# A change to a kernel

A Trainium2 kernel in raw Bass. Each change is traced through the code before it is run; then its result is given, and at the end why.

## The inputs

The reference program's inputs, by name, type and shape:

~~~text
x: float32 [16, 128, 256]
ctx_1024: float32 [16, 128, 256]
L0_attn_Wk: float32 [256, 256]
L0_attn_Wv: float32 [256, 256]
L0_attn_Wo: float32 [256, 256]
L0_attn_freqs: float32 [256]
L0_ffn_router_w: float32 [8, 256]
L0_ffn_up_proj: float32 [8, 256, 512]
L0_ffn_down_proj: float32 [8, 256, 256]
~~~

## The kernel

This version passes the check below. Parts that the changes do not touch are left out, as marked.

~~~python
from contextlib import ExitStack
import numpy as np
import concourse.bass as bass
from concourse import mybir
ALU = mybir.AluOpType
ACT = mybir.ActivationFunctionType
AX_X = mybir.AxisListType.X
F32 = mybir.dt.float32
F32R = mybir.dt.float32r
F16 = mybir.dt.float16
I32 = mybir.dt.int32
P = 128
B, T, D = 16, 128, 256
KC = D // P
PAIRS = B // 2
E, DH = 8, 256
TOPK = 2
N = B * T
TILES = (N * TOPK + E * (P - 1)) // P
# ... lines 20 to 23 left out
ROUND = 12582912.0
TWO_PI = 2.0 * np.pi
TURN_HI = 6.28125
TURN_MID = float(np.float32(np.round((TWO_PI - TURN_HI) * 2.0 ** 21) / 2.0 ** 21))
TURN_LO = float(np.float32(TWO_PI - TURN_HI - TURN_MID))
SIN_MAX = 3.1415925
EB, LB = 10, 6
# ... lines 31 to 39 stand in the diff
C_NEG = C_CODE + TOPK * B
C_END = C_NEG + TOPK * B
H_STRICT, H_ONES, H_ROW = 0, P, 2 * P
H_END = 3 * P
W_UP, W_DOWN = 0, KC * 2 * DH
W_END = W_DOWN + KC * D
# ... lines 46 to 52 stand in the diff
def shape_constants():
    i = np.arange(P)
# ... lines 55 to 72 left out
def decoder_block(nc, x, xT, ctxt, ctxT, wvT, woT, freq, routerT, weights, consts, halves, out):
    with ExitStack() as scope:
        def sb(name, shape, dt=F32):
            return scope.enter_context(nc.sbuf_tensor(name, shape, dt))
# ... lines 77 to 80 left out
        const = sb("const", [P, C_END])
# ... lines 82 to 86 left out
        angle = sb("angle", [P, 2, D])
        turns = sb("turns", [P, 2, D])
# ... lines 89 to 101 stand in the diff
            return space[:, taken[0] - words:taken[0]].bitcast(dt)
        work = space[:, 0:8 * 2 * D].rearrange("p (a b n) -> p a b n", a=4, b=2)
# ... lines 104 to 107 left out
        back = sb("back", [P, 2, 2, D])
# ... lines 109 to 136 left out
        st3 = sb("st3", [P, PAIRS, 2, 6])
        mv3 = sb("mv3", [P, PAIRS, 2, 2])
        sd3 = sb("sd3", [P, PAIRS, 2])
        rs3 = sb("rs3", [P, PAIRS, 2])
        shift3 = sb("shift3", [P, PAIRS, 2])
        shift1, shift2 = sb("shift1", [P, 2]), sb("shift2", [P, 2])
        eps3 = sb("eps3", [P, 1])
        half = sb("half", [P, H_END], F16)
# ... lines 145 to 152 left out
        pick = sb("pick", [P, TOPK * B, E])
# ... lines 154 to 161 left out
        need = sb("need", [P, E])
        upto = [sb(f"upto{n}", [P, 2 * E]) for n in range(4)]
        placed = sb("placed", [P, TOPK * B, E])
        rank = sb("rank", [P, TOPK * B])
        tile_in = sb("tile_in", [P, TOPK * B])
        tile_from = sb("tile_from", [P, TOPK * B])
        part = sb("part", [P, TOPK * B])
        tile_no = sb("tile_no", [P, TOPK * B])
        row_no = sb("row_no", [P, TOPK * B])
        beyond = sb("beyond", [P, NE])
# ... lines 172 to 181 stand in the diff
        tile_is_l = part_of_space(TOPK * B * LT // 2, F16).rearrange("p (n r) -> p n r", r=LT)
        code = sb("code", [P, TILES])
        coded = sb("coded", [P, TILES])
# ... lines 185 to 191 stand in the diff
        expert_idx = sb("expert_idx", [P, TILES], I32)
        xs_hi, xs_lo, hid_hi, hid_lo = ([parts[:, RING * n + s, :, :] for s in range(RING)] for n in range(4))
# ... lines 194 to 200 left out
        p_c = ps("p_c", [P, 2, 2, D])
        p_y = ps("p_y", [P, 2, D])
        p_t = ps("p_t", [P, 2, KC, T])
        p_s = ps("p_s", [P, 2 * D])
        p_a = ps("p_a", [P, 2, D])
# ... lines 206 to 209 left out
        r2_7 = [p_c[:, 1, 0, :], p_v[:, 0, :]]
        plog_7 = p_c[:, 0, 0, 0:2 * E].rearrange("p (q e) -> p q e", q=2)
        scores = p_s[:, 0:2 * T].rearrange("p (q s) -> p q s", q=2)
        rowsum = p_r[:, 0:2]
        plog = p_r[:, 64:64 + 2 * E].rearrange("p (q e) -> p q e", q=2)
# ... lines 215 to 223 stand in the diff
        p_down = [p_s[:, 0:D], p_a[:, 0, :], p_r[:, 0:D]]
        rs3_again = p_a[:, 1, 0:2 * PAIRS].rearrange("p (j q) -> p j q", q=2)
        tri = const[:, C_TRI:C_TRI + P]
        ident = const[:, C_IDENT:C_IDENT + P]
        decay = const[:, C_DECAY:C_DECAY + P].rearrange("p (a s) -> p a s", a=1).to_broadcast([P, 2, T])
# ... lines 229 to 233 left out
        gate_ok, row_no_ok, row_hot2_ok = sem("gate_ok"), sem("row_no_ok"), sem("row_hot2_ok")
        off_ok, row_hot3_ok, tile_is_ok = sem("off_ok"), sem("row_hot3_ok"), sem("tile_is_ok")
        second_ok, first_row_ok, rank_ok = sem("second_ok"), sem("first_row_ok"), sem("rank_ok")
        route, shift_ok, exp_ok, chosen_ok, place_ok = (sem(n) for n in (
            "route", "shift_ok", "exp_ok", "chosen_ok", "place_ok"))
        row_hot_ok, tile_hot_ok, inv_ok, index_ok, x2_saved = (sem(n) for n in (
            "row_hot_ok", "tile_hot_ok", "inv_ok", "index_ok", "x2_saved"))
        xs_ok = [sem(f"xs_ok{s}") for s in range(HELD)]
# ... lines 242 to 246 left out
        put_ok = [sem(f"put_ok{s}") for s in range(HELD)]
        y_back = [sem(f"y_back{j}") for j in range(PAIRS)]
        gates_saved, gate_at_ok = sem("gates_saved"), sem("gate_at_ok")
        r3_ok, st3_ok, mv3_ok, sd3_ok, rs3_ok, shift3_ok, res_ok, res2_ok = (sem(n) for n in (
            "r3_ok", "st3_ok", "mv3_ok", "sd3_ok", "rs3_ok", "shift3_ok", "res_ok", "res2_ok"))
        out_ok = sem("out_ok")
# ... lines 253 to 260 left out
        clear_ok = sem("clear_ok")
# ... lines 262 to 275 left out
        def pipeline(engine, step, first=-1):
# ... lines 277 to 291 left out
        def _(sp):
            def flat(v):
# ... lines 294 to 328 left out
            sp.dma_start(const[:], consts).then_inc(const_in, 16)
# ... lines 330 to 332 left out
            sp.dma_start(half[:], halves).then_inc(half_in, 16)
# ... lines 334 to 336 left out
            for q in range(2):
                sp.dma_start(gate_rows[:, EB // 2:, q, :], freqs[:, 0:TOPK * LB // 2].rearrange("p (j c) -> p j c", c=TOPK)).then_inc(
# ... lines 339 to 347 left out
            def store_gates(first, end):
                for q in range(2):
                    sp.dma_start(gate_rows[:, first // 2:end // 2, q, :],
                                 gate_pair[:].rearrange("p (j q) c -> p j q c", q=2)[:, first // 2:end // 2, q, :]).then_inc(
                                     gates_saved, 16)
            sp.wait_ge(gate_ok, 2)
            store_gates(0, EB)
            for s in range(2):
                sp.wait_ge(x2_out[s], 64)
            sp.sem_inc(x2_saved, 1)
# ... lines 358 to 371 stand in the diff
                    sp.wait_ge(res2_ok, j - BY_DVE + 1)
                    sp.dma_start(out[j][:, D:], res[:, j, 1, :]).then_inc(out_ok, 16)
            sp.wait_ge(out_ok, 16 * (2 * PAIRS - BY_DVE))
        @block.tensor
        def _(pe):
# ... lines 377 to 389 left out
            def step(i, s, has):
# ... lines 391 to 412 left out
                if has(1):
                    first = not has(0)
# ... lines 415 to 554 left out
            def above(place, b, new):
                return nc.tensor.matmul(place, half[:, H_ONES:H_ONES + P],
                                        chosen[:, b:b + 1, :].to_broadcast([P, place.shape[1], E]),
                                        start=new, stop=True, skip_group_check=True)
# ... lines 559 to 590 left out
            for c in range(TOPK):
                names = range(c * EB, (c + 1) * EB)
                for n in names:
                    if n in ACT_EARLY:
                        pe.wait_ge(row_hot3_ok, ACT_EARLY.index(n) + 1)
                    elif n in POOL_EARLY:
                        pe.wait_ge(row_hot2_ok, POOL_EARLY.index(n) + 1)
                    else:
                        pe.wait_ge(row_hot_ok, DVE_EARLY.index(n) + 1)
                    if n == 0:
                        pe.wait_ge(logits_ok, 8)
                    last = nc.tensor.matmul(inv_e[c], row_hot[:, n, :], tile_is_e[:, n, :],
                                            start=(n == names[0]), stop=(n == names[-1]))
            last.then_inc(inv_ok, 1)
# ... lines 605 to 612 stand in the diff
            def split_product(dst, lhs_hi, lhs_lo, col, width, start):
                n = 0
# ... lines 615 to 627 left out
            def tile(k, at, has):
# ... lines 629 to 642 left out
                if has(0):
# ... lines 644 to 647 left out
                    if k == 2:
                        pe.wait_ge(rank_ok, 2)
# ... lines 650 to 657 left out
                if has(-2):
# ... lines 659 to 662 left out
                    if k == 2:
                        pe.wait_ge(rank_ok, 2)
                    if k == LATE_INVERSE:
                        pe.wait_ge(tile_is_ok, 3)
                        for c in range(TOPK):
                            names = [*range(c * EB, (c + 1) * EB), *range(NE + c * LB, NE + (c + 1) * LB)]
# ... lines 669 to 676 stand in the diff
                        pe.wait_ge(gather_ok, 2)
                    split_product(p_down[s], hid_hi[s], hid_lo[s], W_DOWN, D, down_at).then_inc(down_ok, 1)
            tile_pipeline(tile)
        @block.vector
# ... lines 681 to 686 stand in the diff
            count = [0]
# ... lines 688 to 700 left out
            def arguments(h):
# ... lines 702 to 706 left out
                nc.vector.tensor_scalar(angle[:, h, :], t, SIN_MAX, -SIN_MAX, ALU.min, ALU.max).then_inc(sine_ok, 1)
# ... lines 708 to 714 left out
            def statistics(j, src, st, mv, r_ok, st_ok, mv_ok):
                dve.wait_ge(r_ok, j + 1)
                for q in range(2):
                    nc.vector.bn_stats(st[:, q, :], src[:, q, :]).then_inc(st_ok, 1)
                dve.wait_ge(st_ok, 2 * j + 2)
                dve.sem_inc(carried, 1)
                for q in range(2):
                    nc.vector.bn_aggr(mv[:, q, :], st[:, q, :]).then_inc(mv_ok, 1)
# ... lines 723 to 742 left out
            def note(name, ins):
                links[0] += 1
                noted[name] = links[0]
                ins.then_inc(route, 1)
            def after_op(name):
                dve.wait_ge(route, noted[name])
            def select(g, c, part):
                first, end = (0, EB) if g == 0 else (EB, B)
# ... lines 751 to 777 left out
            def gates(first, end, part):
                b = slice(first, end)
                if part == 0:
                    dve.wait_ge(exp_ok, 1 if first == 0 else 2)
                    note("tsum", nc.vector.tensor_tensor(tsum[:, b], expd[:, 0, b], expd[:, 1, b], ALU.add))
                elif part == 1:
                    note("gdiff", nc.vector.tensor_tensor(gdiff[:, b], expd[:, 1, b], expd[:, 0, b], ALU.subtract))
                elif part == 2:
                    after_op("tsum")
                    note("tinv", nc.vector.reciprocal(tinv[:, b], tsum[:, b]))
                elif part == 3:
                    after_op("gdiff")
                    after_op("tinv")
                    nc.vector.scalar_tensor_tensor(gate_pair[:, b, 1], gdiff[:, b], 2.0, tinv[:, b], ALU.mult, ALU.mult).then_inc(gate_ok, 1)
                else:
                    after_op("tinv")
                    nc.vector.scalar_tensor_tensor(gate_pair[:, b, 0], expd[:, 0, b], 2.0, tinv[:, b], ALU.mult, ALU.mult).then_inc(gate_ok, 1)
            def make_row(n):
                nc.vector.tensor_scalar(row_hot[:, n, :], half[:, H_ROW:H_ROW + P], row_no[:, n:n + 1],
                                        const[:, C_CODE + n:C_CODE + n + 1], ALU.is_equal, ALU.mult).then_inc(row_hot_ok, 1)
            def running(n):
                by = 2 ** n
                after_op("upto")
                note("upto", nc.vector.tensor_tensor(upto[n + 1][:, E:], upto[n][:, E:], upto[n][:, E - by:2 * E - by], ALU.add))
# ... lines 802 to 845 left out
            def offset(shift, mv, rs, shift_ok):
# ... lines 847 to 885 left out
            nc.vector.reciprocal(vinv[:], vmax[:]).then_inc(vinv_ok, 1)
# ... lines 887 to 889 left out
            nc.vector.reciprocal(rs2[:], sd2[:]).then_inc(rs2_ok, 1)
# ... lines 891 to 903 left out
            nc.vector.reciprocal(vinv[:], vmax[:]).then_inc(vinv_ok, 1)
# ... lines 905 to 908 left out
            dve.wait_ge(c_ok[1], 64)
# ... lines 910 to 916 stand in the diff
            root(sd2, rs2, sd2_ok, rs2_ok, 6)
            offset(shift2, mv2, rs2, shift2_ok)
            shift_by_top(0, EB)
# ... lines 920 to 930 left out
            note("tile_in", nc.vector.tensor_scalar(tile_in[:, 0:NE], part[:, 0:NE], ROUND, -ROUND, ALU.add, ALU.add))
            after_op("tile_in")
            nc.vector.scalar_tensor_tensor(row_no[:, 0:NE], tile_in[:, 0:NE], -float(P), rank[:, 0:NE],
                                           ALU.mult, ALU.add).then_inc(row_no_ok, 1)
# ... lines 935 to 937 left out
            nc.vector.tensor_scalar(need[:], place_e[:, EB, :], -HALF, 1.0 / P, ALU.add, ALU.mult).then_inc(rank_ok, 1)
            dve.wait_ge(rank_ok, 1)
            note("upto", nc.vector.tensor_scalar(upto[0][:, E:], need[:], ROUND, -ROUND, ALU.add, ALU.add))
            running(0)
            dve.wait_ge(row_no_ok, 1)
# ... lines 943 to 961 left out
            note("tile_from", nc.vector.tensor_tensor(tile_from[:, 0:NE], ends[:, 0, :], tile_in[:, 0:NE], ALU.add))
            after_op("tile_from")
            note("beyond", nc.vector.tensor_tensor(beyond[:], tile_from[:, 0:NE], ends[:, 1, :], ALU.is_ge))
            after_op("beyond")
            note("tile_no", nc.vector.scalar_tensor_tensor(tile_no[:, 0:NE], beyond[:], HIDE, tile_from[:, 0:NE], ALU.mult, ALU.add))
            after_op("tile_no")
# ... lines 968 to 971 left out
            note("past", nc.vector.tensor_tensor(past[:, 0:ET, :], const[:, C_ROW:C_ROW + ET].unsqueeze(2).to_broadcast([P, ET, E]),
                                                 caps[:, 1:2, :].to_broadcast([P, ET, E]), ALU.is_ge))
            select(1, 0, 0)
            after_op("past")
            note("expert", nc.vector.tensor_reduce(expert[:, 0:ET], past[:, 0:ET, :], AX_X, ALU.add))
            select(1, 0, 1)
            after_op("expert")
            nc.vector.tensor_scalar(expert_idx[:, 0:ET], expert[:, 0:ET], float(E - 1), float(W_END), ALU.min, ALU.mult).then_inc(
                index_ok, 1)
            select(1, 0, 2)
            def numbers(inv, tiles):
                note("code", nc.vector.tensor_copy(code[:, tiles], inv[0]))
                after_op("code")
                nc.vector.tensor_tensor(gather_idx[:, tiles], inv[1], code[:, tiles], ALU.add).then_inc(gather_ok, 1)
            def targets(inv, tiles, part_no):
                if part_no == 0:
                    note("coded", nc.vector.tensor_tensor(coded[:, tiles], inv[1], code[:, tiles], ALU.add))
                    nc.vector.tensor_scalar(second[:, tiles], inv[1], 0.0, None, ALU.is_gt).then_inc(second_ok, 1)
                elif part_no == 1:
                    after_op("coded")
                    dve.wait_ge(second_ok, 1 if tiles.start == 0 else 2)
# ... lines 993 to 1006 left out
            shift_by_top(EB, B)
# ... lines 1008 to 1010 left out
                targets(inv_e, early, part_no)
# ... lines 1012 to 1089 stand in the diff
                    dve.wait_ge(xhi_ok, k + 2)
                    nc.vector.tensor_tensor(xs_lo[s], p_xt, xs_hi[s].bitcast(F32), ALU.subtract).then_inc(xlo_ok, 1)
# ... lines 1092 to 1098 left out
                if has(-1):
                    s, _ = at(-1)
                    dve.wait_ge(hhi_ok, k)
                    nc.vector.tensor_tensor(hid_lo[s], p_ht, hid_hi[s].bitcast(F32), ALU.subtract).then_inc(hlo_ok, 1)
                if has(-2):
                    row = xs[(k - 2) % HELD][:, 0:D]
                    dve.wait_ge(down_ok, k - 1)
                    dve.wait_ge(gate_at_ok, k - 1)
                    nc.vector.scalar_tensor_tensor(row, p_down[at(-2)[0]], gate_at[:, k - 2:k - 1], row,
# ... lines 1108 to 1133 stand in the diff
            act.wait_ge(eps_ok, 2)
            nc.scalar.activation(unused[:], eps[:], ACT.Sin)
            act.wait_ge(wv_in, 16)
            nc.scalar.activation(wv_hi, wv[:], ACT.Copy).then_inc(wvhi_ok, 1)
            for h in range(2):
# ... lines 1139 to 1142 left out
                nc.scalar.activation(rotor[:, h, 1, :], angle[:, h, :], ACT.Sin).then_inc(rotor_ok, 1)
                act.wait_ge(cosine_ok, h + 1)
                nc.scalar.activation(rotor[:, h, 0, :], rem[:, h, :], ACT.Sin).then_inc(rotor_ok, 1)
            def step(i, s, has):
                if has(-1):
                    act.wait_ge(mv1_ok, 2 * i)
                    nc.scalar.activation(sd1[:], mv1[:, :, 1], ACT.Sqrt, bias=eps[:]).then_inc(sd1_ok, 1)
                    act.wait_ge(t1_ok, i)
                    nc.scalar.activation(x1T[:], p_t[:], ACT.Copy).then_inc(x1T_ok, 1)
                if has(-2):
                    act.wait_ge(mv2_ok, 2 * i - 2)
                    nc.scalar.activation(sd2[:], mv2[:, :, 1], ACT.Sqrt, bias=eps[:]).then_inc(sd2_ok, 1)
                if has(-1):
                    act.wait_ge(sum_ok, i)
                    nc.scalar.activation(vabs[:], rowsum, ACT.Abs).then_inc(vabs_ok, 1)
# ... lines 1158 to 1184 left out
            nc.scalar.activation(vabs[:], rowsum, ACT.Abs).then_inc(vabs_ok, 1)
            act.wait_ge(mv2_ok, 12)
            nc.scalar.activation(sd2[:], mv2[:, :, 1], ACT.Sqrt, bias=eps[:]).then_inc(sd2_ok, 1)
# ... lines 1188 to 1195 left out
            nc.scalar.activation(vabs[:], rowsum, ACT.Abs).then_inc(vabs_ok, 1)
# ... lines 1197 to 1201 left out
            nc.scalar.activation(cs[:, 0, :], c_in[1][:, 0, :], ACT.Copy, scale=vinv[:, 0:1]).then_inc(cs_ok, 1)
            act.wait_ge(mv2_ok, 14)
            nc.scalar.activation(sd2[:], mv2[:, :, 1], ACT.Sqrt, bias=eps[:]).then_inc(sd2_ok, 1)
# ... lines 1205 to 1211 left out
            nc.scalar.activation(sd1[:], mv1[:, :, 1], ACT.Sqrt, bias=eps[:]).then_inc(sd1_ok, 1)
# ... lines 1213 to 1216 left out
            normalised(1, x2[1], r2_7[1], rs1, shift1).then_inc(x2b_ok, 1)
            nc.scalar.activation(unused[:], eps[:], ACT.Exp)
# ... lines 1219 to 1229 stand in the diff
                    distance(ACT_EARLY[place + 1], place + 1)
                make_row(ACT_EARLY[place], place)
            act.wait_ge(half_in, 16)
            act.wait_ge(row_no_ok, 1)
            distance(ACT_EARLY[0], 0)
            early_row(0)
            act.wait_ge(shift_ok, 1)
            nc.scalar.activation(expd[:, :, 0:EB], shifted[:, :, 0:EB], ACT.Exp).then_inc(exp_ok, 1)
# ... lines 1238 to 1245 left out
            nc.scalar.activation(expd[:, :, EB:], shifted[:, :, EB:], ACT.Exp).then_inc(exp_ok, 1)
            nc.scalar.activation(unused[:], eps[:], ACT.Silu)
            def tile(k, at, has):
                if has(1):
# ... lines 1250 to 1252 left out
                    gates = xs[(k + 1) % HELD][:, D:ROW]
                    if k == -1 or k + 1 == ET:
                        act.wait_ge(second_ok, 1 if k == -1 else 2)
                    nc.scalar.activation(gate_at[:, k + 1:k + 2], second[:, k + 1:k + 2], ACT.Identity,
                                         scale=gates[:, 1:2], bias=gates[:, 0:1]).then_inc(gate_at_ok, 1)
# ... lines 1258 to 1270 left out
                if 0 <= k < len(ACT_LATE):
                    if k == 0:
                        act.wait_ge(row_no_ok, 2)
                    distance(ACT_LATE[k], len(ACT_EARLY) + k)
# ... lines 1275 to 1289 stand in the diff
            pool.wait_ge(wvhi_ok, 1)
            pool.wait_ge(cosine_ok, 1)
            nc.gpsimd.tensor_tensor(wv_lo, wv[:], wv_hi.bitcast(F32), ALU.subtract).then_inc(wvlo_ok, 1)
            def step(i, s, has):
                if has(0):
# ... lines 1295 to 1297 left out
                    nc.gpsimd.tensor_tensor(got, back[:, :, 0, :].rearrange("p q (k t) -> p q k t", k=KC),
                                            back[:, :, 1, :].rearrange("p q (k t) -> p q k t", k=KC), ALU.add).then_inc(got_ok, 1)
# ... lines 1300 to 1307 left out
                if has(2):
                    pool.wait_ge(xThi_ok, i + 2)
                    nc.gpsimd.tensor_tensor(xT_lo, xT_in[s], xT_hi.bitcast(F32), ALU.subtract).then_inc(xTlo_ok, 1)
                if has(0):
                    pool.wait_ge(hi_ok, i + 1)
                    nc.gpsimd.tensor_tensor(w_lo[:, bass.ds(i, 1), :].rearrange("p a n -> p (a n)"), w_in[s],
                                            w_hi[:, bass.ds(i, 1), :].rearrange("p a n -> p (a n)").bitcast(F32),
                                            ALU.subtract).then_inc(lo_ok, 1)
            pipeline(pool, step)
            for q in range(2):
# ... lines 1318 to 1320 left out
                nc.gpsimd.tensor_tensor(got[:, q, :, :], back[:, q, 0, :].rearrange("p (k t) -> p k t", k=KC),
                                        back[:, q, 1, :].rearrange("p (k t) -> p k t", k=KC), ALU.add).then_inc(
                                            first_got_ok if q == 0 else got_ok, 1)
            pool.wait_ge(hi_ok, 8)
            nc.gpsimd.tensor_tensor(w_lo[:, PAIRS - 1, :], w_in[1], w_hi[:, PAIRS - 1, :].bitcast(F32),
                                    ALU.subtract).then_inc(lo_ok, 1)
# ... lines 1327 to 1329 left out
            for q in range(2):
                last = nc.gpsimd.tensor_tensor(cs[:, q, :], c_in[0][:, q, :], vinv[:, q:q + 1].to_broadcast([P, D]), ALU.mult)
# ... lines 1332 to 1340 stand in the diff
                nc.gpsimd.indirect_dma_start(xs[k % HELD], None, x2_dram,
                                             bass.IndirectOffsetOnAxis(ap=gather_idx[:, k:k + 1], axis=0)).then_inc(
                                                 xs_ok[k % HELD], 16)
            pool.wait_ge(x2_saved, 1)
# ... lines 1345 to 1355 stand in the diff
                if k + 3 >= ET and has(3):
                    gather(k + 3)
                if k == 2 or k == ET + 2:
                    pool.wait_ge(scatter_ok, 1 if k == 2 else 2)
                if has(-2):
                    s = (k - 2) % HELD
                    pool.wait_ge(ys_ok, k - 1)
# ... lines 1363 to 1372 stand in the diff
    from concourse import mybir as _mybir
    from concourse.bass_utils import run_bass_kernel_spmd as _run
    a = {k: _np.asarray(v) for k, v in inputs.items()}
    def rows(v):
        return v.reshape(PAIRS, 2, T, D).transpose(0, 2, 1, 3).reshape(PAIRS, P, 2 * D)
# ... lines 1378 to 1381 left out
    consts, halves = shape_constants()
# ... lines 1383 to 1404 left out
~~~

## The check

Each version is built for the chip and then run in the instruction-level simulator with its race detector on. The run must end, and the outputs must be finite and agree with the reference within bounds. A version can fail by a data race, a semaphore race, a deadlock, NaN or inf, wrong values, a read of memory that it has not written, or a refusal by the build. The simulator fills memory that was never written with NaN and refuses most reads of bytes that still belong to an earlier tile.

## Change 1, to the kernel above

~~~diff
--- before.py
+++ after.py
@@ -31,9 +31,12 @@
 NE, NL = TOPK * EB, TOPK * LB
 ET = -(-(EB * T * TOPK - E * (P - 1)) // P)
 LT = TILES - ET
-LATE_INVERSE = 8
+LATE_INVERSE = 9
+GROUPS = 3
+FIRST_DONE, NEXT_DONE = ((b * T * TOPK + E * (P - 1)) // P for b in (EB, B - 2))
+LEAD = 16
 ACT_EARLY, POOL_EARLY, DVE_EARLY = (0, 1, 2, 3, 10, 11, 12, 13), (4, 5, 6, 7, 14, 15, 16), (8, 9, 17, 18, 19)
-ACT_LATE, DVE_LATE = (20, 21, 22, 23, 24, 26, 27, 28), (25, 29, 30, 31)
+ACT_LATE, POOL_LATE = (20, 21, 22, 23, 24, 26, 27, 28, 29), (25, 30, 31)
 C_DECAY, C_TRI, C_IDENT, C_ONE, C_ROW = 0, P, 2 * P, 3 * P, 3 * P + 1
 C_PREF = C_ROW + P
 C_CODE = C_PREF + E
@@ -46,7 +49,8 @@
 LATE = 6
 RING = 3
 ROW = D + TOPK
-HELD = 8
+HELD = 13
+AHEAD = 9
 BY_DVE = 6
 HALF = 63.5
 HIDE = 64.0
@@ -89,13 +93,13 @@
         rem = sb("rem", [P, 2, D])
         rotor = sb("rotor", [P, 2, 2, D])
         keep = sb("keep", [P, PAIRS * 2 * D])
-        res = keep[:].rearrange("p (j q d) -> p j q d", q=2, d=D)
         xs = [keep[:, s * ROW:(s + 1) * ROW] for s in range(HELD)]
         w_in = [keep[:, s * W_END:(s + 1) * W_END] for s in range(2)]
         x_in = [keep[:, 2 * W_END + s * 2 * D:2 * W_END + (s + 1) * 2 * D].rearrange("p (q d) -> p q d", q=2)
                 for s in range(2)]
         space = sb("space", [P, PAIRS * TOPK * 2 * D])
         y_all = space[:].rearrange("p (j q c d) -> p j q c d", j=PAIRS, q=2, c=TOPK)
+        res = y_all[:, :, :, 0, :]
         taken = [8 * 2 * D]
         def part_of_space(words, dt=F32):
             taken[0] += words
@@ -172,10 +176,21 @@
         later = sb("later", [P, TOPK * B])
         caps = sb("caps", [P, 2, E])
         full = sb("full", [P, E])
-        offset_e = sb("offset_e", [P, E])
+        need_l = sb("need_l", [P, 2, E])
+        before_ceil = sb("before_ceil", [P, E])
+        looks = sb("looks", [P, 5, E])
+        offsets = sb("offsets", [P, 2, E])
+        run = [sb(f"run{n}", [P, LEAD + GROUPS * E]) for n in range(6)]
+        wanted = turns[:].rearrange("p h d -> p (h d)")[:, 0:5 * NL * E].rearrange("p (w n e) -> p w n e", w=5, e=E)
+        found = sb("found", [P, 5, NL])
+        passed = sb("passed", [P, 2, NL])
+        moved = sb("moved", [P, 2, NL])
+        partial = [sb(f"partial{n}", [P, NL]) for n in range(2)]
+        flat = sb("flat", [P, LT])
+        wraps = [sb(f"wraps{n}", [P, LT]) for n in range(3)]
         bounds = turns[:].rearrange("p h d -> p (h d)")[:, 0:2 * NE * E].rearrange("p (w n e) -> p w n e", w=2, e=E)
         ends = sb("ends", [P, 2, NE])
-        off = back[:].rearrange("p q h d -> p (q h d)").bitcast(F16)[:, 0:(len(ACT_EARLY) + len(ACT_LATE)) * P].rearrange(
+        off = back[:].rearrange("p q h d -> p (q h d)").bitcast(F16)[:, 0:2 * len(ACT_EARLY) * P].rearrange(
             "p (n r) -> p n r", r=P)
         row_hot = part_of_space(TOPK * B * P // 2, F16).rearrange("p (n r) -> p n r", r=P)
         tile_is_e = part_of_space(NE * ET // 2, F16).rearrange("p (n r) -> p n r", r=ET)
@@ -185,7 +200,8 @@
         twice = sb("twice", [P, TILES])
         second = sb("second", [P, TILES])
         padding = sb("padding", [P, TILES])
-        past = angle[:].rearrange("p h d -> p (h d)")[:, 0:TILES * E].rearrange("p (t e) -> p t e", e=E)
+        past_l = angle[:].rearrange("p h d -> p (h d)").bitcast(F16)[:, 0:LT * GROUPS * E].rearrange("p (t e) -> p t e", e=GROUPS * E)
+        past = angle[:].rearrange("p h d -> p (h d)")[:, 0:ET * E].rearrange("p (t e) -> p t e", e=E)
         expert = sb("expert", [P, TILES])
         gather_idx = sb("gather_idx", [P, TILES], I32)
         scatter_idx = sb("scatter_idx", [P, TILES], I32)
@@ -215,9 +231,9 @@
         p_idle = {"c": p_c[:, 0, 0, P:2 * P], "t": p_t[:, 0, 0, :]}
         step_angle, step_turns = [back[:, 0, 0, :], p_a[:, 0, :]], [turns[:, 0, :], p_a[:, 1, :]]
         place_e = p_s[:, 0:(EB + 1) * E].rearrange("p (b e) -> p b e", e=E)
-        place_l = p_c[:, 1, 0, 0:(LB + 1) * E].rearrange("p (b e) -> p b e", e=E)
+        place_l = p_c[:, 1, 0, 0:(LB + 2) * E].rearrange("p (b e) -> p b e", e=E)
         inv_e = [p_a[:, 0, 0:ET], p_r[:, 0:ET]]
-        inv_l = [p_s[:, D:D + LT], p_s[:, D + LT:D + 2 * LT]]
+        inv_l = [p_a[:, 1, 0:LT], p_a[:, 1, LT:2 * LT]]
         p_up = [p_v[:], p_c[:, 0, :, :], p_c[:, 1, :, :]]
         p_xt = p_y[:].rearrange("p q d -> p (q d)")[:, 0:D].rearrange("p (k t) -> p k t", k=KC)
         p_ht = p_t[:, 0, :, :]
@@ -358,14 +374,23 @@
             sp.wait_ge(gate_ok, 4)
             sp.wait_ge(first_row_ok, 48)
             store_gates(EB, B)
-            for s in range(HELD):
-                sp.wait_ge(put_ok[s], 16 * len(range(s, TILES, HELD)))
-            for j in range(PAIRS):
+            def wait_for_tiles(tiles):
+                for s in range(HELD):
+                    sp.wait_ge(put_ok[s], 16 * len(range(s, tiles, HELD)))
+            def load_pair(j):
                 sp.dma_start(y_all[:, j, :, :, :].rearrange("p q c d -> p (q c d)"), y_pairs[j]).then_inc(y_back[j], 16)
+            for j in range(EB // 2):
+                wait_for_tiles(FIRST_DONE + j)
+                load_pair(j)
+            for j in range(EB // 2, PAIRS - 1):
+                wait_for_tiles(NEXT_DONE)
+                load_pair(j)
+            wait_for_tiles(TILES)
+            load_pair(PAIRS - 1)
             for j in range(PAIRS):
                 if j < BY_DVE:
                     sp.wait_ge(res_ok, 2 * j + 2)
-                    sp.dma_start(out[j], res[:, j, :, :].rearrange("p q d -> p (q d)")).then_inc(out_ok, 16)
+                    sp.dma_start(out[j].rearrange("p (q d) -> p q d", q=2), res[:, j, :, :]).then_inc(out_ok, 16)
                 else:
                     sp.wait_ge(res_ok, BY_DVE + j + 1)
                     sp.dma_start(out[j][:, 0:D], res[:, j, 0, :]).then_inc(out_ok, 16)
@@ -605,8 +630,11 @@
             keep_busy(8, ident, "t")
             pe.wait_ge(chosen_ok, 2)
             before(place_l[:, 0:LB, :], EB, B, False)
-            for b in range(EB, B):
-                last = above(place_l[:, b - EB + 1:, :], b, False)
+            for b in range(EB, B - 2):
+                above(place_l[:, b - EB + 1:, :], b, False)
+            above(place_l[:, LB - 1:LB, :], B - 2, False)
+            for b in range(B - 2, B):
+                last = above(place_l[:, LB + 1:, :], b, False)
             last.then_inc(place_ok, 1)
             keep_busy(4, ident, "t")
             pe.wait_ge(index_ok, 1)
@@ -669,8 +697,8 @@
                             for n in names:
                                 if n in ACT_LATE:
                                     pe.wait_ge(row_hot3_ok, len(ACT_EARLY) + ACT_LATE.index(n) + 1)
-                                elif n in DVE_LATE:
-                                    pe.wait_ge(row_hot_ok, len(DVE_EARLY) + DVE_LATE.index(n) + 1)
+                                elif n in POOL_LATE:
+                                    pe.wait_ge(row_hot2_ok, len(POOL_EARLY) + POOL_LATE.index(n) + 1)
                                 nc.tensor.matmul(inv_l[c], row_hot[:, n, :], tile_is_l[:, n, :],
                                                  start=(n == names[0]), stop=(n == names[-1]))
                     if k == LATE_INVERSE + 3:
@@ -681,6 +709,8 @@
         def _(dve):
             for n in range(4):
                 nc.vector.memset(upto[n][:], 0.0).then_inc(clear_ok, 1)
+            for n in range(6):
+                nc.vector.memset(run[n][:, 0:LEAD], 0.0).then_inc(clear_ok, 1)
             nc.vector.memset(eps[:], EPS).then_inc(eps_ok, 1)
             nc.vector.memset(eps3[:], 4.0 * EPS).then_inc(eps_ok, 1)
             dve.wait_ge(freq_in, 16)
@@ -910,7 +940,7 @@
             nc.vector.tensor_scalar(cs[:, 1, :], c_in[1][:, 1, :], vinv[:, 1:2], None, ALU.mult).then_inc(csb_ok, 1)
             dve.wait_ge(x2_ok, 6)
             moments(6, st2, mv2, st2_ok, mv2_ok)
-            dve.wait_ge(clear_ok, 4)
+            dve.wait_ge(clear_ok, 10)
             dve.wait_ge(place_ok, 1)
             note("placed", nc.vector.tensor_tensor(placed[:, 0:NE, :].rearrange("p (c b) e -> p c b e", c=TOPK), picks[0],
                                                    place_e[:, 0:EB, :].unsqueeze(1).to_broadcast([P, TOPK, EB, E]), ALU.mult))
@@ -1012,78 +1042,121 @@
             dve.wait_ge(place_ok, 2)
             note("placed", nc.vector.tensor_tensor(placed[:, NE:, :].rearrange("p (c b) e -> p c b e", c=TOPK), picks[1],
                                                    place_l[:, 0:LB, :].unsqueeze(1).to_broadcast([P, TOPK, LB, E]), ALU.mult))
-            nc.vector.tensor_scalar(need[:], place_l[:, LB, :], HALF, 1.0 / P, ALU.add, ALU.mult).then_inc(rank_ok, 1)
+            nc.vector.tensor_scalar(need_l[:], place_l[:, LB:, :], HALF, 1.0 / P, ALU.add, ALU.mult).then_inc(rank_ok, 1)
             after_op("placed")
             note("rank", nc.vector.tensor_reduce(rank[:, NE:], placed[:, NE:, :], AX_X, ALU.add))
             dve.wait_ge(rank_ok, 2)
-            note("tiles", nc.vector.tensor_scalar(offset_e[:], need[:], ROUND, -ROUND, ALU.add, ALU.add))
+            note("looks", nc.vector.tensor_scalar(looks[:, 2:4, :], need_l[:], ROUND, -ROUND, ALU.add, ALU.add))
             def late_routing(k):
                 if k == -1:
                     note("full", nc.vector.tensor_tensor(full[:], caps[:, 1, :], caps[:, 0, :], ALU.subtract))
+                    note("ceil", nc.vector.tensor_scalar(before_ceil[:], need[:], 2 * HALF / P, ROUND, ALU.add, ALU.add))
                     after_op("rank")
                     note("part", nc.vector.tensor_scalar(part[:, NE:], rank[:, NE:], -HALF, 1.0 / P, ALU.add, ALU.mult))
-                    after_op("full")
-                    note("upto", nc.vector.tensor_tensor(upto[0][:, E:], offset_e[:], full[:], ALU.subtract))
+                    after_op("ceil")
+                    note("looks", nc.vector.tensor_scalar(looks[:, 1, :], before_ceil[:], -ROUND, None, ALU.add))
                     after_op("part")
                     note("tile_in", nc.vector.tensor_scalar(tile_in[:, NE:], part[:, NE:], ROUND, -ROUND, ALU.add, ALU.add))
-                    running(0)
+                    after_op("looks")
+                    note("run", nc.vector.tensor_tensor(run[0][:, LEAD:LEAD + E], looks[:, 1, :], full[:], ALU.subtract))
+                    note("run", nc.vector.tensor_tensor(run[0][:, LEAD + E:].rearrange("p (g e) -> p g e", e=E),
+                                                        looks[:, 2:4, :], looks[:, 1:3, :], ALU.subtract))
                     after_op("tile_in")
                     nc.vector.scalar_tensor_tensor(row_no[:, NE:], tile_in[:, NE:], -float(P), rank[:, NE:],
                                                    ALU.mult, ALU.add).then_inc(row_no_ok, 1)
                 if k == 0:
-                    running(1)
-                    note("later", nc.vector.tensor_scalar(later[:, NE:], tile_in[:, NE:], HIDE, None, ALU.add))
-                    running(2)
+                    for n in range(5):
+                        by = 2 ** n
+                        after_op("run")
+                        note("run", nc.vector.tensor_tensor(run[n + 1][:, LEAD:], run[n][:, LEAD:],
+                                                            run[n][:, LEAD - by:LEAD - by + GROUPS * E], ALU.add))
+                if k == 1:
                     note("later", nc.vector.scalar_tensor_tensor(later[:, 0:NE], beyond[:], HIDE, tile_in[:, 0:NE], ALU.mult, ALU.add))
-                if k == 1:
-                    after_op("upto")
-                    note("offset", nc.vector.scalar_tensor_tensor(offset_e[:], upto[3][:, E - 1:2 * E - 1], -HIDE, full[:],
-                                                                  ALU.add, ALU.subtract))
+                    after_op("run")
+                    note("offset", nc.vector.tensor_tensor(looks[:, 0, :], run[5][:, LEAD - 1:LEAD - 1 + E], full[:], ALU.subtract))
+                    note("offsets", nc.vector.tensor_tensor(offsets[:], run[5][:, LEAD - 1 + E:LEAD - 1 + GROUPS * E].rearrange(
+                        "p (g e) -> p g e", e=E), looks[:, 1:3, :], ALU.subtract))
+                    after_op("offsets")
+                    note("delta", nc.vector.tensor_tensor(looks[:, 3, :], offsets[:, 0, :], looks[:, 0, :], ALU.subtract))
+                    note("delta", nc.vector.tensor_tensor(looks[:, 4, :], offsets[:, 1, :], offsets[:, 0, :], ALU.subtract))
+                if k == 2:
+                    after_op("delta")
+                    note("wanted", nc.vector.tensor_tensor(wanted, pick[:, NE:, :].unsqueeze(1).to_broadcast([P, 5, NL, E]),
+                                                           looks[:].unsqueeze(2).to_broadcast([P, 5, NL, E]), ALU.mult))
                     gates(EB, B, 0)
-                    after_op("offset")
-                    note("placed", nc.vector.tensor_tensor(placed[:], pick[:], offset_e[:].unsqueeze(1).to_broadcast([P, TOPK * B, E]),
-                                                           ALU.mult))
-                if k == 2:
+                if k == 3:
+                    after_op("wanted")
+                    note("found", nc.vector.tensor_reduce(found[:], wanted, AX_X, ALU.add))
+                    gates(EB, B, 1)
+                if k == 4:
+                    after_op("found")
+                    note("passed", nc.vector.tensor_tensor(passed[:], tile_in[:, NE:].unsqueeze(1).to_broadcast([P, 2, NL]),
+                                                           found[:, 1:3, :], ALU.is_ge))
+                    note("partial", nc.vector.tensor_tensor(partial[0][:], found[:, 0, :], tile_in[:, NE:], ALU.add))
+                    after_op("passed")
+                    note("moved", nc.vector.tensor_tensor(moved[:], passed[:], found[:, 3:5, :], ALU.mult))
+                    gates(EB, B, 2)
+                    after_op("moved")
+                    note("partial", nc.vector.tensor_tensor(partial[1][:], partial[0][:], moved[:, 0, :], ALU.add))
+                    after_op("partial")
+                    note("tile_no", nc.vector.tensor_tensor(tile_no[:, NE:], partial[1][:], moved[:, 1, :], ALU.add))
+                if k == 5:
+                    note("placed", nc.vector.tensor_tensor(placed[:, 0:NE, :], pick[:, 0:NE, :],
+                                                           looks[:, 0:1, :].to_broadcast([P, NE, E]), ALU.mult))
+                    gates(EB, B, 3)
                     after_op("placed")
-                    note("tile_from", nc.vector.tensor_reduce(tile_from[:], placed[:], AX_X, ALU.add))
-                    gates(EB, B, 1)
-                    gates(EB, B, 2)
+                    note("tile_from", nc.vector.tensor_reduce(tile_from[:, 0:NE], placed[:, 0:NE, :], AX_X, ALU.add))
+                    gates(EB, B, 4)
                     after_op("tile_from")
-                    note("tile_no", nc.vector.tensor_tensor(tile_no[:], tile_from[:], later[:], ALU.add))
-                if k == 3 or k == 4:
-                    rows = slice(0, TOPK * B // 2) if k == 3 else slice(TOPK * B // 2, TOPK * B)
+                    note("tile_no", nc.vector.scalar_tensor_tensor(tile_no[:, 0:NE], tile_from[:, 0:NE], -HIDE, later[:, 0:NE],
+                                                                   ALU.add, ALU.add))
+                if k == 6 or k == 7:
+                    rows = slice(0, TOPK * B // 2) if k == 6 else slice(TOPK * B // 2, TOPK * B)
                     after_op("tile_no")
                     nc.vector.tensor_tensor(tile_is_l[:, rows, :],
                                             half[:, H_ROW:H_ROW + LT].unsqueeze(1).to_broadcast([P, TOPK * B // 2, LT]),
                                             tile_no[:, rows].unsqueeze(2).to_broadcast([P, TOPK * B // 2, LT]),
                                             ALU.is_equal).then_inc(tile_is_ok, 1)
-                if k == 4:
-                    dve.wait_ge(row_no_ok, 2)
-                if k == 5:
-                    make_row(DVE_LATE[0])
-                    make_row(DVE_LATE[1])
-                if k == 6:
-                    make_row(DVE_LATE[2])
-                    gates(EB, B, 3)
-                if k == 7:
-                    make_row(DVE_LATE[3])
-                    gates(EB, B, 4)
+                if k == 8:
+                    note("past", nc.vector.tensor_tensor(past_l, const[:, C_ROW:C_ROW + LT].unsqueeze(2).to_broadcast([P, LT, GROUPS * E]),
+                                                         run[5][:, LEAD:].unsqueeze(1).to_broadcast([P, LT, GROUPS * E]), ALU.is_ge))
                 if k == LATE_INVERSE:
                     numbers(inv_l, late)
                     targets(inv_l, late, 0)
                 if k == LATE_INVERSE + 1:
-                    note("past", nc.vector.tensor_tensor(past[:, 0:LT, :],
-                                                         const[:, C_ROW:C_ROW + LT].unsqueeze(2).to_broadcast([P, LT, E]),
-                                                         upto[3][:, E:].unsqueeze(1).to_broadcast([P, LT, E]), ALU.is_ge))
                     after_op("past")
-                    note("expert", nc.vector.tensor_reduce(expert[:, ET:], past[:, 0:LT, :], AX_X, ALU.add))
+                    note("flat", nc.vector.tensor_reduce(flat[:], past_l, AX_X, ALU.add))
                 if k == LATE_INVERSE + 2:
+                    after_op("flat")
+                    note("wraps", nc.vector.tensor_scalar(wraps[0][:], flat[:], float(E), -float(E), ALU.is_ge, ALU.mult))
+                    note("wraps", nc.vector.tensor_scalar(wraps[1][:], flat[:], 2.0 * E, -float(E), ALU.is_ge, ALU.mult))
+                    after_op("wraps")
+                    note("wrap", nc.vector.tensor_tensor(wraps[2][:], wraps[0][:], wraps[1][:], ALU.add))
+                    after_op("wrap")
+                    note("expert", nc.vector.tensor_tensor(expert[:, ET:], flat[:], wraps[2][:], ALU.add))
                     after_op("expert")
                     nc.vector.tensor_scalar(expert_idx[:, ET:], expert[:, ET:], float(E - 1), float(W_END),
                                             ALU.min, ALU.mult).then_inc(index_ok, 1)
+                if k == LATE_INVERSE + 3:
                     targets(inv_l, late, 1)
-                if k == LATE_INVERSE + 3:
+                if k == LATE_INVERSE + 4:
                     targets(inv_l, late, 2)
+                if k == TILES:
+                    pair_stats(0)
+                if k == TILES + 1:
+                    pair_stats(1)
+                    pair_moments(0)
+                    pair_stats(2)
+                    pair_moments(1)
+                    pair_moments(2)
+            def pair_stats(j):
+                dve.wait_ge(r3_ok, j + 1)
+                for q in range(2):
+                    nc.vector.bn_stats(st3[:, j, q, :], res[:, j, q, :]).then_inc(st3_ok, 1)
+            def pair_moments(j):
+                dve.wait_ge(st3_ok, 2 * j + 2)
+                for q in range(2):
+                    nc.vector.bn_aggr(mv3[:, j, q, :], st3[:, j, q, :]).then_inc(mv3_ok, 1)
             def tile(k, at, has):
                 if has(1):
                     s, _ = at(1)
@@ -1108,26 +1181,37 @@
                                                    ALU.mult, ALU.add).then_inc(ys_ok, 1)
                 late_routing(k)
             tile_pipeline(tile)
-            for j in range(PAIRS + 1):
-                if j < PAIRS:
-                    dve.wait_ge(r3_ok, j + 1)
-                    for q in range(2):
-                        nc.vector.bn_stats(st3[:, j, q, :], res[:, j, q, :]).then_inc(st3_ok, 1)
-                if j > 0:
-                    dve.wait_ge(sd3_ok, j)
-                    nc.vector.reciprocal(rs3_again[:, j - 1, :], sd3[:, j - 1, :]).then_inc(rs3_ok, 1)
-                    nc.vector.reciprocal(rs3[:, j - 1, :], sd3[:, j - 1, :]).then_inc(rs3_ok, 1)
-                if j < PAIRS:
-                    dve.wait_ge(st3_ok, 2 * j + 2)
-                    for q in range(2):
-                        nc.vector.bn_aggr(mv3[:, j, q, :], st3[:, j, q, :]).then_inc(mv3_ok, 1)
-                if j > 0:
-                    dve.wait_ge(rs3_ok, 2 * j)
-                    nc.vector.scalar_tensor_tensor(shift3[:, j - 1, :], mv3[:, j - 1, :, 0], -1.0, rs3_again[:, j - 1, :],
-                                                   ALU.mult, ALU.mult).then_inc(shift3_ok, 1)
-                if j > BY_DVE:
-                    nc.vector.tensor_scalar(res[:, j - 1, 1, :], res[:, j - 1, 1, :], mv3[:, j - 1, 1, 0:1],
-                                            rs3[:, j - 1, 1:2], ALU.subtract, ALU.mult).then_inc(res2_ok, 1)
+            batches = [0]
+            def pair_scales(first, end):
+                js = slice(first, end)
+                batches[0] += 1
+                dve.wait_ge(sd3_ok, batches[0])
+                nc.vector.reciprocal(rs3_again[:, js, :], sd3[:, js, :]).then_inc(rs3_ok, 1)
+                nc.vector.reciprocal(rs3[:, js, :], sd3[:, js, :]).then_inc(rs3_ok, 1)
+                dve.wait_ge(rs3_ok, 2 * batches[0])
+                nc.vector.scalar_tensor_tensor(shift3[:, js, :], mv3[:, js, :, 0], -1.0, rs3_again[:, js, :],
+                                               ALU.mult, ALU.mult).then_inc(shift3_ok, 1)
+            def second_half(j):
+                nc.vector.tensor_scalar(res[:, j, 1, :], res[:, j, 1, :], mv3[:, j, 1, 0:1], rs3[:, j, 1:2],
+                                        ALU.subtract, ALU.mult).then_inc(res2_ok, 1)
+            pair_scales(0, 3)
+            pair_stats(3)
+            pair_stats(4)
+            pair_moments(3)
+            pair_moments(4)
+            pair_stats(5)
+            pair_scales(3, 5)
+            pair_stats(6)
+            pair_moments(5)
+            pair_moments(6)
+            pair_scales(5, 7)
+            second_half(6)
+            dve.wait_ge(y_back[7], 16)
+            nc.vector.tensor_tensor(res[:, 7, :, :], y_all[:, 7, :, 0, :], y_all[:, 7, :, 1, :], ALU.add).then_inc(r3_ok, 1)
+            pair_stats(7)
+            pair_moments(7)
+            pair_scales(7, 8)
+            second_half(7)
         @block.scalar
         def _(act):
             act.dma_start(wv[:], wvT).then_inc(wv_in, 16)
@@ -1219,11 +1303,11 @@
             act.wait_ge(t2_ok, 8)
             nc.scalar.activation(x1T[:], p_t[:], ACT.Copy).then_inc(x2T_ok, 1)
             def distance(n, place):
-                nc.scalar.activation(off[:, place, :], half[:, H_ROW:H_ROW + P], ACT.Abs, scale=-1.0,
+                nc.scalar.activation(off[:, place % (2 * len(ACT_EARLY)), :], half[:, H_ROW:H_ROW + P], ACT.Abs, scale=-1.0,
                                      bias=row_no[:, n:n + 1]).then_inc(off_ok, 1)
             def make_row(n, place):
                 act.wait_ge(off_ok, place + 1)
-                nc.scalar.activation(row_hot[:, n, :], off[:, place, :], ACT.Relu, scale=const[:, C_NEG + n:C_NEG + n + 1],
+                nc.scalar.activation(row_hot[:, n, :], off[:, place % (2 * len(ACT_EARLY)), :], ACT.Relu, scale=const[:, C_NEG + n:C_NEG + n + 1],
                                      bias=const[:, C_CODE + n:C_CODE + n + 1]).then_inc(row_hot3_ok, 1)
             def early_row(place):
                 if place + 1 < len(ACT_EARLY):
@@ -1275,15 +1359,29 @@
                     make_row(ACT_LATE[k], len(ACT_EARLY) + k)
             tile_pipeline(tile)
             nc.scalar.activation(unused[:], eps[:], ACT.Sqrt)
-            for j in range(PAIRS + 1):
-                if j < PAIRS:
-                    act.wait_ge(mv3_ok, 2 * j + 2)
-                    nc.scalar.activation(sd3[:, j, :], mv3[:, j, :, 1], ACT.Sqrt, bias=eps3[:]).then_inc(sd3_ok, 1)
-                if j > 0:
-                    act.wait_ge(shift3_ok, j)
-                    for q in range(2 if j <= BY_DVE else 1):
-                        nc.scalar.activation(res[:, j - 1, q, :], res[:, j - 1, q, :], ACT.Identity,
-                                             scale=rs3[:, j - 1, q:q + 1], bias=shift3[:, j - 1, q:q + 1]).then_inc(res_ok, 1)
+            def pair_roots(first, end):
+                act.wait_ge(mv3_ok, 2 * end)
+                nc.scalar.activation(sd3[:, first:end, :], mv3[:, first:end, :, 1], ACT.Sqrt, bias=eps3[:]).then_inc(sd3_ok, 1)
+            def pair_rows(j, halves):
+                for q in range(halves):
+                    nc.scalar.activation(res[:, j, q, :], res[:, j, q, :], ACT.Identity,
+                                         scale=rs3[:, j, q:q + 1], bias=shift3[:, j, q:q + 1]).then_inc(res_ok, 1)
+            pair_roots(0, 3)
+            act.wait_ge(shift3_ok, 1)
+            pair_rows(0, 2)
+            pair_rows(1, 2)
+            pair_rows(2, 2)
+            pair_roots(3, 5)
+            act.wait_ge(shift3_ok, 2)
+            pair_rows(3, 2)
+            pair_rows(4, 2)
+            pair_roots(5, 7)
+            act.wait_ge(shift3_ok, 3)
+            pair_rows(5, 2)
+            pair_rows(6, 1)
+            pair_roots(7, 8)
+            act.wait_ge(shift3_ok, 4)
+            pair_rows(7, 1)
         @block.gpsimd
         def _(pool):
             nc.gpsimd.memset(key[:], 0.0).then_inc(zeros_ok, 1)
@@ -1332,9 +1430,14 @@
             last.then_inc(cs_ok, 1)
             pool.wait_ge(half_in, 16)
             pool.wait_ge(row_no_ok, 1)
-            for n in POOL_EARLY:
+            def make_row(n):
                 nc.gpsimd.tensor_scalar(row_hot[:, n, :], half[:, H_ROW:H_ROW + P], row_no[:, n:n + 1],
                                         const[:, C_CODE + n:C_CODE + n + 1], ALU.is_equal, ALU.mult).then_inc(row_hot2_ok, 1)
+            def add_pair(j):
+                pool.wait_ge(y_back[j], 16)
+                nc.gpsimd.tensor_tensor(res[:, j, :, :], y_all[:, j, :, 0, :], y_all[:, j, :, 1, :], ALU.add).then_inc(r3_ok, 1)
+            for n in POOL_EARLY:
+                make_row(n)
             def gather(k):
                 if k >= HELD:
                     pool.wait_ge(put_ok[k % HELD], 16 * (k // HELD))
@@ -1345,11 +1448,9 @@
             pool.wait_ge(gates_saved, 32)
             pool.wait_ge(first_row_ok, 48)
             pool.wait_ge(gather_ok, 1)
-            for k in range(RING):
+            for k in range(AHEAD):
                 gather(k)
             def tile(k, at, has):
-                if k + 4 < ET:
-                    gather(k + 4)
                 if k + 3 == ET:
                     pool.wait_ge(gates_saved, 64)
                     pool.wait_ge(gather_ok, 2)
@@ -1363,10 +1464,17 @@
                     nc.gpsimd.indirect_dma_start(
                         y_dram, bass.IndirectOffsetOnAxis(ap=scatter_idx[:, k - 2:k - 1], axis=0),
                         xs[s][:, 0:D], None, bounds_check=TOPK * N - 1, oob_is_err=False).then_inc(put_ok[s], 16)
+                    if AHEAD + k - 2 < ET:
+                        gather(AHEAD + k - 2)
+                if 6 <= k < 6 + len(POOL_LATE):
+                    if k == 6:
+                        pool.wait_ge(row_no_ok, 2)
+                    make_row(POOL_LATE[k - 6])
+                if k >= TILES - 3:
+                    add_pair(k - TILES + 3)
             tile_pipeline(tile)
-            for j in range(PAIRS):
-                pool.wait_ge(y_back[j], 16)
-                nc.gpsimd.tensor_tensor(res[:, j, :, :], y_all[:, j, :, 0, :], y_all[:, j, :, 1, :], ALU.add).then_inc(r3_ok, 1)
+            for j in range(5, PAIRS - 1):
+                add_pair(j)
 def kernel(**inputs):
     import numpy as _np
     import concourse.bacc as _bacc
~~~

### Trace

1. The hunks in diff order.
   - Constants: LATE_INVERSE 9, GROUPS, FIRST_DONE, NEXT_DONE, LEAD, late row split, HELD 13, AHEAD 9.
   - `res` moves from `keep` to `y_all[:, :, :, 0, :]`.
   - New SBUF tiles, `wanted` over `turns`, `past_l` over `angle`, `off` cut to 14 slots.
   - `place_l` gains a block, and `inv_l` moves from p_s to p_a.
   - SP loads pairs early and stores `res` in a strided view.
   - PE: prefix sums and late waits.
   - DVE: clears, late routing, statistics and batches.
   - ACT: ring of `off`, batched tail.
   - Pool: late rows, early adds, gathers ahead.

2. Numbers. TILES = 5112//128 = 39, ET = 13, LT = 26, NE = 20, NL = 12. FIRST_DONE = 3576//128 = 27, NEXT_DONE = 4600//128 = 35. `xs` needs 13*258 = 3354 words of 4096. Slots 11 and 12 now reach x_in[0], which starts at word 3072. Its last user is pair 6, and the gathers wait for `x2_saved`, which follows the stored x2 of every pair. w_in[1] was already under the old slots.

3. `place_l`. For b = 10..13, `above` adds to blocks b-9..7. Block 5 alone then gets b = 14, and block 7 gets 14 and 15. Block 4 holds 10..13, block 5 holds 10..14, block 6 the count before b = 14, and block 7 the total. The early contribution is added in lines left out. 8*8 = 64 columns fit. PE waits `rank_ok` 2 before p_up[2] reuses this bank, and that increment follows both DVE reads.

4. Ceilings. `need` is (v-63.5)/128, and adding 127/128 gives (v+63.5)/128. For v = 0, 1, 128 this is 0.496, 0.504, 1.496, which round to 0, 1, 1. `need` is no longer overwritten, so the early value is still there. Each dependent read follows an `after_op` or another semaphore wait, such as `rank_ok` 2 for `need_l`, and the single `route` counter makes a later note cover an earlier one on the same queue.

5. The scan. `run[n]` has 16+24 words, with shifts 1, 2, 4, 8, 16 from `LEAD - by` ≥ 0. Are the leading words written? Six memsets raise `clear_ok` from 4 to 10, and DVE waits for 10. The last offset read starts at word 15 of `run[5]`, a cleared word.

6. Tile numbers. looks[0] is prefix minus full; the offsets are prefix minus ceil10 and prefix minus ceil14. looks[3] is overwritten by a delta, but its ceiling went into `run[0]` at k = -1. `found` rows 0..4 are offset, two thresholds and two deltas, so a late entry gets its offset plus the deltas it passed. Early entries get tile_from - 64 + tile_in + 64*beyond, negative unless beyond. `wanted` takes 480 of 512 words, and `past_l` 624 halves of 1024. `flat` counts to 24, and two wraps with the min at 7 bring it to an expert. Reduction output is fp32.

7. p_a bank. Can PE's `inv_l` writes meet DVE reading p_down[1]? At k = 9 the down tile is 7, slot 1. PE at k = 8 computed down tile 6 from `hid_lo`, which DVE makes at k = 7, after DVE read tile 4 at k = 6. So the old read is over. DVE at k = 9 first waits `down_ok` 8, which covers tile 7 in the same bank, and then reads `inv_l`. PE's tiles 8 and 9 use p_r and p_s. Tile 10 at k = 12 returns to p_a, behind `gather_ok` 2 and DVE's k = 11 `hid_lo`, so `coded` and `second` have read by then. The Trainium skill's PSUM page says a start flag clears bits of the whole bank, not data; inv_l[0] is complete when inv_l[1] starts, so nothing is lost.

8. Late rows. ACT makes places 7..15 at k = 0..8. Places 14 and 15 reuse `off` slots 0 and 1, read earlier on the same engine and covered by ACT's own later `off_ok` waits; their early rows had already been consumed through `row_hot3_ok`. Pool makes 25, 30, 31 at k = 6, 7, 8 after `row_no_ok` 2; PE waits for 8, 9, 10. `tile_is_ok` reaches 3 at DVE k = 7. PE at k = 9 therefore waits only on earlier trips. Pool operands are all SBUF.

9. Gathers. 0..8 go first, then 9..12 at k = 2..5, then 13 at k = 10 after `gather_ok` 2 from DVE k = 9, and 38 at k = 35. Tile 13 reuses slot 0 behind put_ok[0] ≥ 16; tile 27 waits put_ok[1] ≥ 32. Only one put per slot is in flight. `second_ok` 2 comes at DVE k = 9 for ACT k = 12; `scatter_ok` 2 at DVE k = 13 for Pool k = 15; `index_ok` 2 at k = 11 for tile 13. PE's second index wait is in lines left out.

10. Early pair loads. Tokens of b < 10 lie in early tiles or group 0, at most 27 tiles; b < 14 at most 35. So does a scatter of tile 27 or later touch pair 0 in DRAM? Not by row. The passing code lets late gate stores run beside early gathers of other rows, so disjoint rows of an indirect DMA are accepted there. In SBUF, pairs 4 to 6 cover `row_hot` and most of the tile masks, last read by PE at k = 9, far ahead of put 31. Pairs 0 to 3 cover `work`, words 0..4095. Where `parts`, holding xs_hi and hid_hi, is placed is in lines left out; nothing printed puts it there.

11. Tail waits. Pool adds pairs 0..4 at k = 36..40, needing 27..31 puts already issued. DVE k = 39 takes pair 0 and k = 40 takes 1 and 2. Pool k = 40 needs `ys_ok` 39, raised before DVE blocks on pairs. `r3_ok` 8 comes from DVE only after it waited for 7. ACT roots need mv3 6, 10, 14, 16, and DVE reaches each after scales 0, 1, 2, 3 of its own. `res_ok` totals 12+1+1 = 14 against waits of 13 and 14. `out_ok` is 96+64 = 160, as waited. `rs3_again` writes p_a after `down_ok` 39.

12. Space and semaphores. New SBUF is about 2.2 KiB; ten semaphores are added. Neither total can be formed from the printed lines.

13. Forecast. No printed line yields a fault. The riskiest access is the early `load_pair` into `space` and from the DRAM still being scattered to. It is closed by `wait_for_tiles` with the bounds 27 and 35, and by the k = 9 last read of the routing masks. The remaining doubt is what the left-out lines keep in `work`. The version is expected to pass.

Verdict before the run: it passes the check (chance of passing: 74 in 100).

### Result

The version passed the check. It also gave the right result on a Trainium2 chip.

## Why change 1 passed

A near version failed with a data race:

~~~text
RaceCondition: Single-core race (core 0)
READ(tile_in) without proper synchronization with prior op WRITE(tile_in) which is DVE instruction #286, but this READ is only synchronized with DVE instructions through #285.
Prior Instruction I-3542 : DVE TensorScalarPtr wait:S[route]>=52 out=[dt.float32@tile_in_set+20:[[32, 128], [1, 12]]] in=[dt.float32@part_set+20:[[32, 128], [1, 12]], 12582912, -12582912] op0=AluOpType.add reverse0=False op1=AluOpType.add reverse1=False apply_transpose=False is_tensor_scalar_addr=False is_scalar_tensor_tensor=False is_tensor_tensor_scan=False negate_second_output=False  update:S[route]++1
[cut]
~~~

From that version to this one:

~~~diff
--- before.py
+++ after.py
@@ -1062,4 +1062,5 @@
                     note("run", nc.vector.tensor_tensor(run[0][:, LEAD + E:].rearrange("p (g e) -> p g e", e=E),
                                                         looks[:, 2:4, :], looks[:, 1:3, :], ALU.subtract))
+                    after_op("tile_in")
                     nc.vector.scalar_tensor_tensor(row_no[:, NE:], tile_in[:, NE:], -float(P), rank[:, NE:],
                                                    ALU.mult, ALU.add).then_inc(row_no_ok, 1)
~~~

One easily broken place is the reordered chain in `late_routing(-1)`. `tile_in[:, NE:]` is written, then `after_op("looks")` and two `run` operations follow, and then `row_no[:, NE:]` reads `tile_in`. All of this is on the Vector engine.

`looks` was noted before `tile_in`, so `after_op("looks")` waits for a `route` value one below the one `tile_in` raises. The `run` operations add increments, not waits. Only `after_op("tile_in")` orders the read.

The near version lacks that line. Its message names the write of 12 columns from `part_set+20` to `tile_in_set+20`, instruction #286, waiting on `route` >= 52. It says the read is synchronized only through #285. By the code's order #285 is likely the `looks` write that `after_op("looks")` covers. The reader is cut from the message, and is likely the `row_no` operation, the only one the two versions treat differently.

The rule comes from the message, and the Trainium skill's VectorE page agrees: program order and the DRAIN do not make a same-engine read-after-write safe. That page says one intervening DVE operation removed the stale read in its measurements, and two `run` operations intervene here. Harm on a chip for the near version is therefore open, and not run.

The trace in hindsight. The forecast was right. Step 4 decided it with "Each dependent read follows an `after_op`", which is true for the noted writes, but it never named `after_op("tile_in")` or the weaker wait two operations earlier.

Steps 1 and 8 miscount `ACT_EARLY`, which has 8 entries. So `off` keeps 16 slots and is not "cut to 14". ACT makes places 8..16 at k = 0..8, not 7..15, and only place 16 reuses a slot, slot 0. Step 11 is false where it says that `ys_ok` 39 is "raised before DVE blocks on pairs": `pair_stats(0)` waits at k = 39, before DVE raises it at k = 40. That wait is harmless, since Pool adds pair 0 at k = 36. Step 5 is false: "The last offset read starts at word 15". That is the first one; the last starts at `LEAD - 1 + E` = 23, in words the scan writes.

Step 10 rested on a guess about accepted disjoint rows and on the unprinted place of `parts`; step 12 left the space total open. The pass settles these for the check and the build.

To carry over. When independent operations are moved between a write and its read on the Vector engine, compare the `route` value of the last wait before the read with the one the write raises; a wait on an operation noted earlier does not cover it.
